# A change to a kernel

A Trainium2 kernel in Tile for eight cores. Each change is traced through the code before it is run; then its result is given, and at the end why.

## The inputs

From the reference program:

~~~python
kernel_name = 'mk_conv_preact_d2_conv_nchw64_a99eca'
~~~

The reference program's inputs, by name, type and shape, before any split over the cores:

~~~text
x: bfloat16 [8, 64, 128, 128]
L0_conv_ds_w3: bfloat16 [4, 64, 64, 3, 3]
L0_conv_ds_b3: bfloat16 [4, 64]
L0_conv_ds_w1: bfloat16 [4, 64, 64]
L0_conv_ds_b1: bfloat16 [4, 64]
L0_conv_kg_w1: bfloat16 [8, 16]
L0_conv_kg_b1: bfloat16 [8]
L0_conv_kg_w2: bfloat16 [144, 8]
L0_conv_kg_b2: bfloat16 [144]
L0_conv_lk_filter: bfloat16 [16, 16, 13, 13]
L0_conv_fus_w: bfloat16 [64, 64]
L0_conv_fus_b: bfloat16 [64]
L0_conv_fin_w: bfloat16 [64, 64]
L0_conv_fin_b: bfloat16 [64]
L1_conv_w3: bfloat16 [64, 64, 3, 3]
L1_conv_b3: bfloat16 [64]
L1_conv_w5: bfloat16 [64, 64, 5, 5]
L1_conv_b5: bfloat16 [64]
L1_conv_wr: bfloat16 [64, 10, 1, 1]
L1_conv_br: bfloat16 [64]
~~~

## The kernel

This version passes the check below. Parts that the changes do not touch are left out, as marked.

~~~python
import concourse.bass as bass
import concourse.tile as tile
from concourse import mybir
from concourse.libnrt import PhysicalAddress, logical_to_physical_core_id
from concourse.masks import make_identity
from concourse.replica_groups import get_dma_mask_from_physical
BF = mybir.dt.bfloat16
F32 = mybir.dt.float32
ALU = mybir.AluOpType
ACT = mybir.ActivationFunctionType
AX = mybir.AxisListType
ENG = mybir.EngineType
SZ = [128, 64, 32, 16]
DIL = [1, 5, 7, 9]
def input_shard_spec():
    return {"x": (("core_a", "core_b", "hbm"), None, None, None)}
def kernel(tc, ins, outs):
    nc = tc.nc
    out = outs[0]
    V, S, G, T = nc.vector, nc.scalar, nc.gpsimd, nc.tensor
    def stt(o, a, s, b, op0, op1):
        V.scalar_tensor_tensor(out=o, in0=a, scalar=s, in1=b, op0=op0, op1=op1)
# ... lines 23 to 27 left out
    ):
        def bank(dt=F32, n=512):
            return psa.tile([128, n], dt, tag="a", name="bank")
        def small(dt=F32, n=512):
            return psb.tile([128, n], dt, tag="b", name="small")
        X1s = keep.tile([128, 2, 8, 512], BF, name="X1s")
        XN2 = keep.tile([128, 68, 132], BF, name="XN2")
        W5T = cst.tile([128, 59, 64], BF, name="W5T")
        BIAS = cst.tile([128, 1], F32, name="BIAS")
        CB = cst.tile([128, 8], F32, name="CB")
        GM = cst.tile([128, 128], F32, name="GM")
        NHALF = cst.tile([128, 1], F32, name="NHALF")
        EPST = cst.tile([128, 2], F32, name="EPST")
        GMS = cst.tile([128, 128], F32, name="GMS")
        GMD = [cst.tile([128, 128], F32, name=f"GMD{k}") for k in range(2)]
        EPS = 1e-5
        def gn_finish(parts, name, after=None, mid=None):
            p = bank()
            for n, (m, t2) in enumerate(parts):
                T.matmul(p[:, 0:2], m, t2, start=(n == 0), stop=(n == len(parts) - 1))
            if after:
                after()
            g2 = cst.tile([128, 2], F32, name=name + "g2")
            V.tensor_tensor(out=g2[:], in0=p[:, 0:2], in1=EPST[:], op=ALU.add)
            nv = cst.tile([128, 1], F32, name=name + "nv")
            stt(nv[:], g2[:, 0:1], g2[:, 0:1], g2[:, 1:2], ALU.mult, ALU.subtract)
            V.tensor_scalar(out=nv[:], in0=nv[:], scalar1=-1.0, scalar2=EPS, op0=ALU.mult, op1=ALU.max)
            sc = cst.tile([128, 1], F32, name=name + "sc")
            G.tensor_tensor(out=sc[:], in0=nv[:], in1=NHALF[:], op=ALU.pow)
            if mid:
                mid()
            nb = cst.tile([128, 1], F32, name=name + "nb")
            stt(nb[:], g2[:, 0:1], -1.0, sc[:], ALU.mult, ALU.mult)
            return sc, nb
        with tc.sbuf_pool(name="l0", bufs=1) as l0:
            su_cm = tc.sbuf_pool(name="su", bufs=1)
            su = su_cm.__enter__()
            X = l0.tile([128, 64, 128], BF, name="X")
            XN = XN2[:, 1:67, 1:131]
            xv = ins["x"][0].rearrange("c (h r) w -> h c r w", h=2)
            w3r = su.tile([64, 4, 576], BF, name="w3r")
# ... lines 69 to 72 left out
            w1r = l0.tile([64, 4, 64], BF, name="w1r")
            lkl = su.tile([16, 16, 169], BF, name="lkl")
            vec = l0.tile([64, 24], BF, name="vec")
            wl5 = l0.tile([64, 1600], BF, name="wl5")
            wl3 = l0.tile([64, 576], BF, name="wl3")
            fus = su.tile([64, 64], BF, name="fus")
            fin = su.tile([64, 64], BF, name="fin")
            kg1T = l0.tile([16, 8], BF, name="kg1T")
            kgb1 = l0.tile([128, 8], BF, name="kgb1")
            kw2 = su.tile([16, 9, 8], BF, name="kw2")
            kb2 = su.tile([16, 9], BF, name="kb2")
# ... lines 84 to 102 left out
            I32 = l0.tile([128, 128], F32, name="I32")
            make_identity(nc, I32[:])
            I = l0.tile([128, 128], BF, name="I")
# ... lines 106 to 109 left out
            g32 = l0.tile([128, 32], F32, name="g32")
# ... lines 111 to 116 left out
            bm4 = l0.tile([128, 4], F32, name="bm4")
            V.tensor_reduce(out=bm4[:], in_=I32[:].rearrange("p (a q c) -> p q a c", a=2, q=4), axis=AX.XY, op=ALU.add)
            m16 = l0.tile([128, 16], F32, name="m16")
            V.tensor_reduce(out=m16[:], in_=I32[:].rearrange("p (a c) -> p c a", c=16), axis=AX.X, op=ALU.add)
            def warm(n):
                p = bank()
                for _ in range(n):
                    T.matmul(p[:], I[:], X[:, 0:4, :], start=True, stop=True)
            def run(g):
                for _ in g:
                    pass
            def zero(eng, t):
                eng.memset(t.rearrange("p a b -> p (a b)").bitcast(F32), 0.0)
# ... lines 130 to 133 left out
            XP = [None]
            R, F, RS = [], [], []
            for l in range(4):
                s, d = SZ[l], DIL[l]
                if l:
                    xp = l0.tile([128, s + 2 * d, s + 2 * d], BF, name=f"XP{l}")
                    XP.append(xp)
                r = l0.tile([128, s // 2, s + 4], BF, name=f"R{l}")
# ... lines 142 to 144 left out
                f = l0.tile([128, s // 2 + 6, s // 4 + 4], BF, name=f"F{l}")
                F.append(f)
                RS.append(l0.tile([128, 16], F32, name=f"RS{l}"))
            w3c = su.tile([64, 4, 9, 64], BF, name="w3c")
            W3T = l0.tile([128, 4, 9, 64], BF, name="W3T")
            Gt = su.tile([16, 22, 16, 16], BF, name="Gt")
            G.memset(Gt[:].rearrange("p a b c -> p (a b c)").bitcast(F32), 0.0)
            def w3copy(l):
                G.tensor_copy(w3c[:, l], w3r[:, l].rearrange("o (i t) -> o t i", t=9))
            def w3prep(l):
                p = small(BF, 576)
                for t in range(9):
                    for u in (0, 64):
                        T.transpose(p[u:u + 64, 64 * t:64 * t + 64], w3c[:, l, t], I[0:64, 0:64])
                S.activation(out=W3T[:, l], in_=p[:], func=ACT.Copy, scale=1.0 / 4 ** l)
            gd = l0.tile([128, 1], F32, name="gd")
            S.activation(out=gd[:], in_=NHALF[:], func=ACT.Gelu)
            dch, ach = [1, 2, 4, 6, 7], [0, 3, 5]
            st1 = l0.tile([128, 10, 6], F32, name="st1")
            sqa = l0.tile([128, 2, 3], F32, name="sqa")
# ... lines 165 to 168 left out
            for k, q in enumerate(ach):
                xs = X[:, 8 * q:8 * q + 8, :].rearrange("p a b -> p (a b)")
                j1 = su.tile([128, 1024], BF, tag="junk", name="junk", bufs=2)
                S.activation(out=j1[:], in_=xs, func=ACT.Copy, accum_out=sqa[:, 0, k:k + 1])
                j2 = su.tile([128, 1024], BF, tag="junk", name="junk", bufs=2)
# ... lines 174 to 179 left out
            LP = l0.tile([128, 20, 16, 16], BF, name="LP")
# ... lines 181 to 186 left out
            mv = l0.tile([128, 2], F32, name="mv")
            V.bn_aggr(out=mv[:], in_=st1[:])
            sq = l0.tile([128, 2], F32, name="sq")
# ... lines 190 to 193 left out
            def norm(eng, o, i, s, b):
                eng.tensor_scalar(out=o, in0=i, scalar1=s, scalar2=b, op0=ALU.mult, op1=ALU.add)
# ... lines 196 to 199 left out
            Vp = su.tile([128, 32, 128], BF, name="Vp")
            P1 = su.tile([128, 32, 64], BF, name="P1")
            V2 = su.tile([128, 16, 64], BF, name="V2")
            P2 = su.tile([128, 16, 32], BF, name="P2")
            V3 = su.tile([128, 8, 32], BF, name="V3")
            P3 = su.tile([128, 8, 16], BF, name="P3")
            def place(l, P):
                s, d = SZ[l], DIL[l]
                for r in range(2):
                    for h in range(2):
                        o = XP[l][64 * r:64 * r + 64, d + h * s // 2:d + h * s // 2 + s // 2, d:d + s]
                        V.tensor_copy(o, P[64 * h:64 * h + 64])
# ... lines 212 to 225 left out
            w3d = l0.tile([64, 9, 64], BF, name="w3d")
            G.tensor_copy(w3d[:], wl3[:].rearrange("o (i t) -> o t i", t=9))
            def pools():
                V.tensor_tensor(out=V2[:], in0=P1[:, 0::2, :], in1=P1[:, 1::2, :], op=ALU.add)
                V.tensor_tensor(out=P2[:], in0=V2[:, :, 0::2], in1=V2[:, :, 1::2], op=ALU.add)
                V.tensor_tensor(out=V3[:], in0=P2[:, 0::2, :], in1=P2[:, 1::2, :], op=ALU.add)
                V.tensor_tensor(out=P3[:], in0=V3[:, :, 0::2], in1=V3[:, :, 1::2], op=ALU.add)
                place(1, P1)
                place(2, P2)
                place(3, P3)
            DW = [None] * 4
            DB = [None] * 4
            D = [l0.tile([128, SZ[l] // 2 + 6, SZ[l] // 4 + 2], BF, name=f"D{l}") for l in range(2)]
# ... lines 239 to 296 left out
            def smallw():
# ... lines 298 to 302 left out
                W1P = l0.tile([128, 4, 2, 32], BF, name="W1P")
# ... lines 304 to 310 left out
                finT = l0.tile([64, 64], BF, name="finT")
                V.tensor_copy(finT[:], p[0:64, 0:64])
                yield
                p = small()
                T.matmul(p[0:64, 0:64], fus[:], finT[:], start=True, stop=True)
                FFT = l0.tile([64, 64], BF, name="FFT")
                FFi = l0.tile([64, 64], BF, name="FFi")
# ... lines 318 to 320 left out
                yield
                p = small()
                for l in range(4):
                    for u in (0, 64):
                        T.matmul(p[u:u + 64, 64 * l:64 * l + 64], w1r[:, l], FFi[:], start=True, stop=True)
                AT = l0.tile([128, 4, 64], BF, name="AT")
                V.tensor_copy(AT[:].rearrange("p l o -> p (l o)"), p[:, 0:256])
                yield
                p = small()
                sel8 = l0.tile([64, 8, 16], BF, name="sel8")
                V.tensor_copy(sel8[:], I[0:64, 0:16].unsqueeze(1).broadcast_to([64, 8, 16]))
                sel = sel8[:].rearrange("p a b -> p (a b)")
                T.matmul(p[:, 0:64], sel, FFT[:], start=True, stop=True)
                T.matmul(p[:, 64:68], sel, vec[:, 4:8], start=True, stop=True)
                FFA = l0.tile([128, 4, 64], BF, name="FFA")
                for q in range(4):
                    V.tensor_scalar(out=FFA[:, q, :], in0=p[:, 0:64], scalar1=bm4[:, q:q + 1], scalar2=None, op0=ALU.mult)
                b1F = l0.tile([128, 4], F32, name="b1F")
                V.tensor_copy(b1F[:], p[:, 64:68])
                yield
                bs = l0.tile([64, 2], BF, name="bs")
                V.tensor_scalar(out=bs[:, 0:1], in0=vec[:, 8:9], scalar1=4.0, scalar2=None, op0=ALU.mult)
                b1s = l0.tile([64, 1], F32, name="b1s")
                V.tensor_reduce(out=b1s[:], in_=vec[:, 4:8], axis=AX.X, op=ALU.add)
                V.tensor_copy(bs[:, 1:2], b1s[:])
                p = small()
                for u in (0, 64):
                    T.matmul(p[u:u + 64, 0:1], finT[:], bs[:, 0:1], start=True, stop=False)
                    T.matmul(p[u:u + 64, 0:1], FFi[:], bs[:, 1:2], start=False, stop=True)
                c0 = l0.tile([128, 1], F32, name="c0")
                V.tensor_tensor(out=c0[:], in0=vd[:, 9:10], in1=p[:, 0:1], op=ALU.add)
                yield
                p = small()
                for l in range(4):
                    for u in (0, 64):
                        T.matmul(p[u:u + 64, 8 * l:8 * l + 8], w1r[0:16, l], kg1T[:], start=True, stop=True)
                    T.matmul(p[:, 32 + 8 * l:40 + 8 * l], vec[0:16, 4 + l:5 + l].broadcast_to([16, 128]), kg1T[:], start=True, stop=True)
                WK = l0.tile([128, 4, 8], F32, name="WK")
                V.tensor_copy(WK[:].rearrange("p l h -> p (l h)"), p[:, 0:32])
                ck = l0.tile([128, 4, 8], F32, name="ck")
                V.tensor_tensor(out=ck[:], in0=p[:, 32:64].rearrange("p (l h) -> p l h", l=4), in1=kgb1[:].unsqueeze(1).broadcast_to([128, 4, 8]), op=ALU.add)
                box.update(dict(vd=vd, W1P=W1P, AT=AT, FFA=FFA, b1F=b1F, c0=c0, WK=WK, ck=ck))
            def biases():
                vd = box['vd']
                wsum = l0.tile([128, 1], F32, name="wsum")
                V.tensor_reduce(out=wsum[:], in_=vd[:, 14:23], axis=AX.X, op=ALU.add)
                stt(BIAS[:], vd[:, 13:14], vd[:, 11:12], vd[:, 12:13], ALU.mult, ALU.add)
                stt(BIAS[:], wsum[:], vd[:, 10:11], BIAS[:], ALU.mult, ALU.add)
                nb3 = l0.tile([128, 1], F32, name="nb3")
                V.tensor_scalar(out=nb3[:], in0=vd[:, 10:11], scalar1=-1.0, scalar2=None, op0=ALU.mult)
                wsm = l0.tile([128, 4], F32, name="wsm")
# ... lines 372 to 379 left out
            vd = box["vd"] = l0.tile([128, 24], F32, name="vd")
            def vdprep():
                p = small()
                for u in (0, 64):
                    T.matmul(p[u:u + 64, 0:23], I[0:64, 0:64], vec[:, 0:23], start=True, stop=True)
                V.tensor_copy(vd[:, 0:23], p[:, 0:23])
            LB = l0.tile([128, 7, 4, 2, 64], BF, name="LB")
            LW = l0.tile([128, 48, 9], F32, name="LW")
            LS = l0.tile([128, 7, 2, 128], BF, name="LS")
            def lkprep2():
                for by in range(7):
                    V.tensor_copy(LB[:, by].rearrange("p b o c -> p o b c"),
                                  LP[:, 2 * by:2 * by + 2].rearrange("p o (b x) c -> p o b (x c)", b=4))
                for b in range(3):
                    for bx in range(2):
                        V.tensor_copy(LW[:, 16 * b + 8 * bx:16 * b + 8 * bx + 8, :].rearrange("p (o x) t -> p o x t", o=2),
                                      LP[:, 14 + 2 * b:16 + 2 * b, 4 + 4 * bx:8 + 4 * bx, 0:9])
            def lkprep3():
                lv = LB[:].rearrange("p a (q b) o c -> p (a q) b (o c)", b=2)
                V.tensor_tensor(out=LS[:].rearrange("p a q m -> p (a q) m"), in0=lv[:, :, 0], in1=lv[:, :, 1], op=ALU.add)
            sg = smallw()
            def nx():
                next(sg, None)
            ns = [conv3(0, {(0, 5): vdprep, 1: nx, (2, 5): nx, 2: nx, (3, 5): nx, 3: nx, (4, 5): nx, 4: lambda: (nx(), pools()),
                            5: lambda: w3prep(1), 6: lambda: (w3prep(2), w3prep(3), lkprep2(), lkprep3())})]
            biases()
            W1P, AT, FFA, b1F, c0, WK, ck = (box[k] for k in ("W1P", "AT", "FFA", "b1F", "c0", "WK", "ck"))
            su_cm.__exit__(None, None, None)
            md_cm = tc.sbuf_pool(name="md", bufs=1)
            md = md_cm.__enter__()
            X1 = X
            def l1weights():
                accb = md.tile([64, 59, 64], BF, name="accb")
                acc = md.tile([64, 45, 64], F32, name="acc")
                S.activation(out=acc[:, 0:25], in_=wl5[:].rearrange("o (i t) -> o t i", t=25), func=ACT.Copy, scale=vd[0:64, 13:14])
                G.memset(acc[:, 25:45].rearrange("p a b -> p (a b)"), 0.0)
                w3q = w3d[:].rearrange("o (a b) i -> o a (b i)", a=3)
                av = acc[:, 0:25].rearrange("o (a b) i -> o a (b i)", a=5)
                nwr = md.tile([64, 9], F32, name="nwr")
                V.tensor_scalar(out=nwr[:], in0=vd[0:64, 14:23], scalar1=-1.0, scalar2=None, op0=ALU.mult)
                tmp = md.tile([64, 3, 64], F32, name="tmpw")
                def gacc(o, w, k):
                    G.tensor_scalar(out=tmp[:], in0=w, scalar1=nwr[:, k:k + 1], scalar2=None, op0=ALU.mult)
                    G.tensor_tensor(out=o, in0=o, in1=tmp[:], op=ALU.add)
                for sh in range(3):
                    b = 2 - sh
                    for base, ky, sw in ((25, 2, 2), (30, 0, 0)):
                        gacc(acc[:, base + b:base + b + 3], w3d[:, 3 * ky:3 * ky + 3], 3 * sh + sw)
                for sw in range(3):
                    a = 2 - sw
                    for base, kx, sh in ((35, 2, 2), (40, 0, 0)):
                        gacc(acc[:, base + a:base + a + 3], w3d[:, kx::3], 3 * sh + sw)
                for q, (tap, k) in enumerate(((8, 9), (6, 3), (2, 7), (0, 1))):
                    G.tensor_scalar(out=accb[:, 45 + q], in0=w3d[:, tap], scalar1=vd[0:64, 13 + k:14 + k], scalar2=None, op0=ALU.mult)
                G.tensor_copy(accb[:, 25:45], acc[:, 25:45])
                yield accb
                for sh in range(3):
                    for sw in range(3):
                        a, b = 2 - sw, 2 - sh
                        o = av[:, a:a + 3, 64 * b:64 * b + 192]
                        stt(o, w3q, vd[0:64, 14 + 3 * sh + sw:15 + 3 * sh + sw], o, ALU.mult, ALU.add)
                        yield
                am = acc[:, 0:25].rearrange("o (a b) i -> o a b i", a=5)
                bm = accb[:, 0:25].rearrange("o (a b) i -> o a b i", a=5)
                G.tensor_tensor(out=accb[:, 49:59].rearrange("o (a q) i -> o a q i", q=2), in0=am[:, :, 0:4:2], in1=am[:, :, 1:4:2], op=ALU.add)
                S.copy(bm[:, :, 0::2], am[:, :, 0::2])
                S.mul(bm[:, :, 1::2], am[:, :, 1::2], -1.0)
                yield
            def l1transposes(accb):
                for b0, b1 in ((0, 16), (16, 32), (48, 59), (32, 48)):
                    nt = b1 - b0
                    p = small(BF, 1024)
                    for t in range(b0, b0 + nt):
                        for u in (0, 64):
                            T.transpose(p[u:u + 64, 64 * (t - b0):64 * (t - b0) + 64], accb[:, t], I[0:64, 0:64])
                    if b0 == 48:
                        yield lambda: V.tensor_copy(W5T[:, 48:59, :].rearrange("p a b -> p (a b)"), p[:, 0:704])
                    else:
                        S.copy(W5T[:, b0:b1, :].rearrange("p a b -> p (a b)"), p[:, 0:64 * nt])
                        yield
            def dyn(levels):
                hds = {}
                rss, ps, hps = {}, {}, {}
                for l in levels:
                    rss[l] = md.tile([128, 1], F32, name=f"rs{l}")
                    V.tensor_reduce(out=rss[l][:], in_=RS[l][:, 0:ns[l]], axis=AX.X, op=ALU.add)
                yield
                p = small()
                for l in levels:
                    T.matmul(p[:, 8 * l:8 * l + 8], rss[l][:].broadcast_to([128, 128]), WK[:, l, :], start=True, stop=True)
                for l in levels:
                    hp = md.tile([128, 8], F32, name=f"hp{l}")
                    stt(hp[:], p[:, 8 * l:8 * l + 8], 1.0 / (SZ[l] * SZ[l]), ck[:, l, :], ALU.mult, ALU.add)
                    hds[l] = md.tile([128, 9], F32, name=f"hd{l}")
                    V.memset(hds[l][:, 8:9], 1.0)
# ... lines 475 to 477 left out
                def front(l):
                    pr = md.tile([128, 48, 9], F32, tag="pr", name="pr")
                    V.tensor_tensor(out=pr[:], in0=LW[:], in1=hds[l][:].unsqueeze(1).broadcast_to([128, 48, 9]), op=ALU.mult)
                    kt = md.tile([128, 48], F32, tag="kt", name="kt", bufs=2)
                    V.tensor_reduce(out=kt[:], in_=pr[:], axis=AX.X, op=ALU.add)
                    dms[l] = md.tile([128, 48, 16], BF, tag="dm", name="dm", bufs=2)
                    (V if len(levels) == 1 else G).tensor_tensor(out=dms[l][:], in0=kt[:].unsqueeze(2).broadcast_to([128, 48, 16]),
                                                                 in1=m16[:].unsqueeze(1).broadcast_to([128, 48, 16]), op=ALU.mult)
                def back(l):
                    dw = DW[l] = md.tile([128, 3, 2, 2, 64], BF, name=f"DW{l}")
                    V.tensor_tensor(out=dw[:].rearrange("p a b o c -> p a (b o c)"), in0=dms[l][:].rearrange("p (a b) c -> p a (b c)", a=3),
                                    in1=LB[:, 2:5, 1:3].rearrange("p a b o c -> p a (b o c)"), op=ALU.add)
                    if l < 2:
                        db = DB[l] = md.tile([128, 3, 2, 128], BF, name=f"DB{l}")
                        V.tensor_tensor(out=db[:], in0=dw[:].rearrange("p a b o c -> p a b (o c)"),
                                        in1=LB[:, 2:5, 0:4:3].rearrange("p a b o c -> p a b (o c)"), op=ALU.add)
# ... lines 494 to 499 left out
            LO = [None] + [md.tile([128, SZ[l] // 2, SZ[l] // 4], BF, name=f"LO{l}") for l in range(1, 4)]
            LO0 = {j0: md.tile([128, 2, jn, 32], BF, name=f"LO0_{j0}") for j0, jn in ((0, 16), (16, 8), (24, 8))}
            def lk(l, k=0, parts=1):
                s = SZ[l]
                nb = s // 4
                def rows(t, o):
                    if l:
                        return t[:, o:o + s // 2]
                    return t[:, o + 8 * k:o + 8 * k + 40].rearrange("p (a j) i -> p a j i", j=8)[:, 0::4]
                n_ = min(512, (s // 2) * nb)
                p = bank()
                order = [(by, bx) for by in range(7) for bx in range(4) if not (2 <= by <= 4 and 1 <= bx <= 2)]
                order += [(by, bx) for by in range(2, 5) for bx in range(1, 3)]
                for n, (by, bx) in enumerate(order):
                    if 2 <= by <= 4 and 1 <= bx <= 2:
                        w = DW[l][:, by - 2, bx - 1]
                    else:
                        w = LB[:, by, bx]
                    T.matmul(p[:, 0:n_], w.rearrange("p o c -> p (o c)"), rows(F[l], by)[..., bx:bx + nb],
                             start=(n == 0), stop=(n == 27))
                    if parts > 1 and n % (28 // parts) == 28 // parts - 1 and n < 27:
                        yield
                if l:
                    S.copy(LO[l][:].rearrange("p a b -> p (a b)"), p[:, 0:n_])
                else:
                    S.copy(rows(LO[l], 0), p[:, 0:n_].rearrange("p (a j i) -> p a j i", a=2, j=8))
                yield
            def lkw(l, j0=0, jn=16, every=99):
                s = SZ[l]
                nb = s // 4
                def rows(t, o):
                    if l:
                        return t[:, o:o + s // 2]
                    return t[:, o + j0:o + j0 + 32 + jn].rearrange("p (a j) i -> p a j i", j=jn)[:, 0::32 // jn]
                n_ = 32 * jn if l == 0 else 256
                view = "p (a j i) -> p a j i" if l == 0 else "p (j i) -> p j i"
                kw = dict(a=2, j=jn) if l == 0 else dict(i=nb // 2)
                isd = lambda by, q, m: 2 <= by <= 4 and (m == 1 or (m == 0 and q == 1) or (m == 2 and q == 0))
                tb = md.tile([128, 512], F32, tag="tb", name="tb", bufs=2)
                tv = tb[:, 0:n_].rearrange(view, **kw)
                lo = LO0[j0][:] if l == 0 else LO[l][:]
                taps = [(by, q) for by in range(7) for q in range(2)]
                acc = {m: bank() for m in (1, 0, 2)}
                seq = [(m, n, t) for m in (1, 0, 2) for n, t in enumerate([t for t in taps if not isd(*t, m)])]
                for m in (1, 0, 2):
                    dyt = [t for t in taps if isd(*t, m)]
                    seq += [(m, 14 - len(dyt) + n, t) for n, t in enumerate(dyt)]
                for cnt, (m, n, (by, q)) in enumerate(seq):
                    p = acc[m]
                    dy = isd(by, q, m)
                    if m == 1:
                        w = DB[l][:, by - 2, q] if dy else LS[:, by, q]
                        x = rows(F[l], by)[..., 2 * q + 1:2 * q + nb:2]
                    else:
                        w = (DW[l][:, by - 2, 1 - m // 2] if dy else LB[:, by, 2 * q + m // 2]).rearrange("p o c -> p (o c)")
                        x = rows(D[l], by)[..., 2 * q + m // 2:2 * q + m // 2 + nb - 1:2]
                    T.matmul(p[:, 0:n_], w, x, start=(n == 0), stop=(n == 13))
                    if n == 13:
                        pv = p[:, 0:n_].rearrange(view, **kw)
                        if m == 1:
                            S.copy(tb[:, 0:n_], p[:, 0:n_])
                        elif m == 0:
                            V.tensor_tensor(out=lo[..., 0::2], in0=tv, in1=pv, op=ALU.add)
                        else:
                            V.tensor_tensor(out=lo[..., 1::2], in0=tv, in1=pv, op=ALU.subtract)
                    if (cnt + 1) % every == 0:
                        yield
                yield
            Z = [None] * 4
            def lo_rows(l, r, c, j, jn):
                if l:
                    return LO[l][64 * r:64 * r + 64, j:j + jn, :]
                j -= 32 * c
                j0 = max(k for k in LO0 if k <= j)
                return LO0[j0][64 * r:64 * r + 64, c, j - j0:j - j0 + jn, :]
            def fuse(l, g, jn):
                s = SZ[l]
                ps = [bank(), bank()]
                def js(c):
                    return (32 * c if l == 0 else 0) + g * jn
                if l == 0:
                    T.matmul(ps[1][:], I[:], X[:, 8 * g:8 * g + 7:2, :], start=True, stop=False)
                for r in range(2):
                    for c in range(2):
                        T.matmul(ps[r][64 * c:64 * c + 64, 0:jn * s], AT[64 * r:64 * r + 64, l, :],
                                 R[l][64 * r:64 * r + 64, js(c):js(c) + jn, 2:2 + s], start=(l > 0 or r == 0), stop=False)
                if l < 3:
                    for r in range(2):
                        for c in range(2):
                            T.matmul(ps[r][64 * c:64 * c + 64, 0:jn * s], I[64 * r:64 * r + 64, 64 * r:64 * r + 64],
                                     Z[l + 1][64 * r:64 * r + 64, js(c):js(c) + jn, :].unsqueeze(3).broadcast_to([64, jn, s // 2, 2]),
                                     start=False, stop=False)
                for q in range(4):
                    ox = 3 - q
                    for r in range(2):
                        for c in range(2):
                            T.matmul(ps[r][64 * c:64 * c + 64, 0:jn * s].rearrange("p (j x) -> p j x", x=s)[:, :, ox::4], FFA[64 * r:64 * r + 64, q, :],
                                     lo_rows(l, r, c, js(c), jn), start=False, stop=(q == 3))
                return ps
            def zfuse(l):
                s = SZ[l]
                z = md.tile([128, s, s], BF, name=f"Z{l}")
                jn = min(s // 2, 512 // s)
                for g in range((s // 2) // jn):
                    ps = fuse(l, g, jn)
                    for r in range(2):
                        row0 = 2 * g * jn + 1 - r
                        o, i = z[:, row0:row0 + 2 * jn - 1:2, :], ps[r][:, 0:jn * s].rearrange("p (j x) -> p j x", x=s)
                        if r:
                            S.copy(o, i)
                        else:
                            V.tensor_copy(o, i)
                Z[l] = z
            DX = {0: keep.tile([128, 12, 132], BF, name="DX0")}
            def diff(g, r0, r1):
                if g not in DX:
                    DX[g] = stg.tile([128, 12, 132], BF, name="DX1") if g == 1 else DX[g - 2]
                V.tensor_tensor(out=DX[g][:, r0:r1, 0:131], in0=XN2[:, 8 * g + r0:8 * g + r1, 0:131],
                                in1=XN2[:, 8 * g + r0:8 * g + r1, 1:132], op=ALU.subtract)
            st2 = md.tile([128, 8, 6], F32, name="st2")
            s2 = md.tile([128, 2, 8], F32, name="s2")
            def bn(g):
                V.bn_stats(out=st2[:, g, :], in_=X1[:, 8 * g + 1:8 * g + 8:2, :])
            def final(g):
                ps = fuse(0, g, 4)
                if g == 7:
                    bn(6)
                o = X1[:, 8 * g + 1:8 * g + 8:2, :]
                stt(o, ps[0][:].rearrange("p (j x) -> p j x", x=128), c0[:], X[:, 8 * g + 1:8 * g + 8:2, :], ALU.add, ALU.add)
                if 0 < g < 7:
                    bn(g - 1)
                S.activation(out=X1[:, 8 * g:8 * g + 7:2, :], in_=ps[1][:].rearrange("p (j x) -> p j x", x=128), func=ACT.Identity,
                             bias=c0[:], accum_out=s2[:, 0, g:g + 1])
                jk = md.tile([128, 512], BF, tag="jk", name="jk", bufs=1)
                S.activation(out=jk[:], in_=ps[1][:], func=ACT.Square, bias=c0[:], accum_out=s2[:, 1, g:g + 1])
                for h in range(2):
                    for e in range(2):
                        nc.sync.dma_start(out=X1s[64 * e:64 * e + 64, h, g, :],
                                          in_=X1[64 * h:64 * h + 64, 8 * g + 4 * e:8 * g + 4 * e + 4, :].rearrange("p a b -> p (a b)"))
            f0 = fatt(0)
            d0 = dyn([0])
            ns.append(conv3(1, {0: lambda: (next(d0), next(f0), next(f0)), 1: lambda: (next(f0), next(f0))}))
            ns.append(conv3(2, {0: lambda: (next(d0), run(f0))}))
            f1 = fatt(1)
            next(f1)
            run(d0)
            ns.append(conv3(3))
            run(f1)
            d1 = dyn([3, 2, 1])
            a0 = lkw(0, 0, 16, 7)
            next(a0)
            run(fatt(2))
            run(fatt(3))
            next(d1)
            next(a0)
            next(a0)
            next(a0)
            next(d1)
            run(d1)
            lw = l1weights()
            accb = next(lw)
            run(a0)
            run(lk(3))
            run(lk(2))
            for _ in range(3):
                next(lw)
            run(lkw(1))
            zfuse(3)
            a1 = lkw(0, 16, 8, 7)
            next(a1)
            next(lw)
            zfuse(2)
            next(a1)
            next(lw)
            zfuse(1)
            final(0)
            next(lw)
            next(lw)
            next(a1)
            next(a1)
            final(1)
            next(lw)
            next(lw)
            run(a1)
            a2 = lkw(0, 24, 8, 7)
            for g in range(2, 5):
                final(g)
                if g == 2:
                    run(lw)
                next(a2)
                next(a2)
            run(a2)
            final(5)
            final(6)
            final(7)
            bn(7)
            lt = l1transposes(accb)
            next(lt)
            next(lt)
            mv2 = md.tile([128, 2], F32, name="mv2")
            V.bn_aggr(out=mv2[:], in_=st2[:])
            sq2 = md.tile([128, 2], F32, name="sq2")
            V.tensor_reduce(out=sq2[:], in_=s2[:], axis=AX.X, op=ALU.add)
            stt(mv2[:, 1:2], mv2[:, 0:1], mv2[:, 0:1], mv2[:, 1:2], ALU.mult, ALU.add)
            warm(6)
            ev = []
            sc2, nb2 = gn_finish([(GMS[:], sq2[:]), (GMD[1][:], mv2[:])], "gn2", lambda: (ev.append(next(lt)), warm(8)), lambda: (ev[0](), run(lt)))
            norm(V, XN2[64:128, 0:2, 2:130], X1[0:64, 62:64, :], sc2[0:64], nb2[0:64])
            norm(V, XN2[:, 2:12, 2:130], X1[:, 0:10, :], sc2[:], nb2[:])
            S.activation(out=XN2[:, 52:66, 2:130], in_=X1[:, 50:64, :], func=ACT.Identity, bias=nb2[:], scale=sc2[:])
            S.activation(out=XN2[0:64, 66:68, 2:130], in_=X1[64:128, 0:2, :], func=ACT.Identity, bias=nb2[64:128], scale=sc2[64:128])
            diff(0, 0, 10)
            for q0, q1 in ((10, 30), (30, 50)):
                norm(V, XN2[:, 2 + q0:2 + q1, 2:130], X1[:, q0:q1, :], sc2[:], nb2[:])
            diff(0, 10, 12)
            md_cm.__exit__(None, None, None)
        with tc.sbuf_pool(name="stg", bufs=1) as stg:
            def mm5(g, o, n, bb):
                ps, pb = [bank(), bank()], [bb(), bb()]
                N = 64 * n
                for m, k in ((0, 0), (1, 0), (2, 1)):
                    taps = [(ky, q) for ky in range(5) for q in range(3 - k)]
                    for t, (ky, q) in enumerate(taps):
                        if m == 0:
                            wt = 49 + 2 * ky + q if q < 2 else 5 * ky + 4
                        else:
                            wt = 5 * ky + 2 * q + k
                        for h in range(2):
                            for c in range(2):
                                r0 = 4 * c + o + ky
                                if m == 0:
                                    x = XN2[64 * h:64 * h + 64, 8 * g + r0:8 * g + r0 + n, 2 * q + 1:2 * q + 128:2]
                                else:
                                    x = DX[g][64 * h:64 * h + 64, r0:r0 + n, 2 * q + k:2 * q + k + 127:2]
                                T.matmul((ps if m else pb)[h][64 * c:64 * c + 64, N * (m // 2):N * (m // 2) + N], W5T[64 * h:64 * h + 64, wt, :], x,
                                         start=(t == 0), stop=(t == len(taps) - 1))
                    yield ps, pb
            def corrections():
                pc = [small(), small()]
                for h in range(2):
                    for sd in range(2):
                        for c in range(2):
                            corner = c == h
                            for t in range(5):
                                col = 2 if sd == 0 else 129
                                r0 = 4 * c + t
                                mv = v_rows(XN2, h, r0, col)
                                T.matmul(pc[h][64 * c:64 * c + 64, 32 * sd:32 * sd + 32], W5T[64 * h:64 * h + 64, 35 + 5 * sd + t, :], mv,
                                         start=(t == 0), stop=(t == 4 and not corner))
                            if corner:
                                n = 32 * sd + (0 if h == 0 else 31)
                                rr = 2 if h == 0 else 65
                                col = 2 if sd == 0 else 129
                                T.matmul(pc[h][64 * c:64 * c + 64, n:n + 1], W5T[64 * h:64 * h + 64, 45 + 2 * h + sd, :],
                                         XN2[64 * h:64 * h + 64, rr, col:col + 1], start=False, stop=True)
                for h in range(2):
                    rr = 2 if h == 0 else 65
                    for t in range(5):
                        T.matmul(pc[h][64 * h:64 * h + 64, 64:192], W5T[64 * h:64 * h + 64, 25 + 5 * h + t, :],
                                 XN2[64 * h:64 * h + 64, rr, t:t + 128], start=(t == 0), stop=(t == 4))
                xs = [X1s[:, h].rearrange("p g (r x) -> p (g r) x", x=128) for h in range(2)]
                for h in range(2):
                    for sd in range(2):
                        col = 127 * sd
                        stt(xs[h][:, :, col], pc[h][:, 32 * sd:32 * sd + 32], CB[:, 2 + sd:3 + sd], xs[h][:, :, col], ALU.add, ALU.add)
                def rowfix(h):
                    a = 64 * h
                    row = xs[h][a:a + 64, 31 * h, :]
                    stt(row, pc[h][a:a + 64, 64:192], CB[a:a + 64, h:h + 1], row, ALU.add, ALU.add)
                    for sd in range(2):
                        e = xs[h][a:a + 64, 31 * h, 127 * sd:127 * sd + 1]
                        V.tensor_scalar(out=e, in0=e, scalar1=CB[a:a + 64, 4 + 2 * h + sd:5 + 2 * h + sd], scalar2=None, op0=ALU.add)
                rowfix(0)
                return rowfix
            def v_rows(xn, h, r0, col):
                base = xn[64 * h:64 * h + 64, :, col]
                if r0 + 64 <= 68:
                    return base[:, r0:r0 + 64].rearrange("p (g r) -> p g r", r=8)[:, :, 0:4]
                lo = r0 - 4
                return base[:, lo:lo + 64].rearrange("p (g r) -> p g r", r=8)[:, :, 4:8]
            SUB = [(g, o, 2) for g in range(8) for o in (0, 2)]
            ST = [stg.tile([128, 8, 2, 128 * n], BF, name=f"ST{k}") for k, (g, o, n) in enumerate(SUB)]
            ov = out[:].rearrange("b c (h k e r) w -> e c b h k r w", h=2, k=8, e=2)
            with tc.collective(replica_groups=[list(range(8))], shared_outs=[s[:, 1:8] for s in ST], sems=len(SUB)) as cc:
                for k, (g, o, n) in enumerate(SUB):
                    mm = mm5(g, o, n, small if k > 1 else bank)
                    N = 64 * n
                    ps, pb = next(mm)
                    if k == 0:
                        run(mm)
                        rowfix = corrections()
                    tq = [stg.tile([128, 2 * N], F32, tag="tq", name="tq", bufs=4) for h in range(2)]
                    for h in range(2):
                        stt(tq[h][:].rearrange("p (x m) -> p x m", m=2), pb[h][:, 0:N].unsqueeze(2).broadcast_to([128, N, 2]), BIAS[:],
                            X1s[:, h, g, 128 * o:128 * o + 128 * n].rearrange("p (x m) -> p x m", m=2), ALU.add, ALU.add)
                    if g < 7:
                        diff(g + 1, 3 * o, 3 * o + 6)
                    run(mm)
                    for h in range(2):
                        V.tensor_tensor(out=ST[k][:, 0, h, :].rearrange("p (x m) -> p x m", m=2), in0=tq[h][:].rearrange("p (x m) -> p x m", m=2),
                                        in1=ps[h][:, 0:2 * N].rearrange("p (m x) -> p x m", m=2), op=ALU.add)
                    if k == 0:
                        rowfix(1)
                    ok = [[ov[e][:, :, h, g, o:o + n].rearrange("c b r w -> c b (r w)") for h in range(2)] for e in range(2)]
                    for arm in tc.SwitchCoreId([ENG.Pool, ENG.SP, ENG.Activation], n=128):
                        rank = arm.logical % 8
                        me = int(arm) % 128
                        root = logical_to_physical_core_id(arm.logical - rank, arm.node_id_4, trn_type="TRN2")
                        pa = PhysicalAddress.from_phys(root, node_id=arm.node_id_4)
                        if rank:
                            cc.remote_dma(ST[k][:, rank].rearrange("p h x -> p (h x)"), ST[k][:, 0].rearrange("p h x -> p (h x)"),
                                          remote_sem=cc.sems[k], pid=pa.pnc, routing_id=pa.rid, dma_engine_mask=get_dma_mask_from_physical(me, root))
                        else:
                            tot = 0
                            for r in range(1, 8):
                                src = logical_to_physical_core_id(arm.logical + r, arm.node_id_4, trn_type="TRN2")
                                tot += bin(get_dma_mask_from_physical(src, me)).count("1")
                            if k == 0:
                                cc.wait_entry_barrier(synchronizes=[s[:, 1:8] for s in ST])
                            cc.wait_inc(cc.sems[k], tot, acquire=[ST[k][:, 1:8]])
                            for e in range(2):
                                for h in range(2):
                                    (nc.sync, nc.scalar)[k % 2].dma_start(out=ok[e][h], in_=ST[k][64 * e:64 * e + 64, :, h])
        man.__exit__(None, None, None)
~~~

## The check

Each version is built for the chip and then run in the instruction-level simulator with its race detector on. The run must end, and the outputs must be finite and agree with the reference within bounds. A version can fail by a data race, a semaphore race, a deadlock, NaN or inf, wrong values, a read of memory that it has not written, or a refusal by the build. The simulator fills memory that was never written with NaN and refuses most reads of bytes that still belong to an earlier tile. Tile gives a tile its slot at its first write; tiles of one tag take their slots in the order in which the code first writes them, while other ready work may be reordered; a deadlock over slots is found when the kernel is built.

## Change 1, to the kernel above

~~~diff
--- before.py
+++ after.py
@@ -440,13 +440,11 @@
                         stt(o, w3q, vd[0:64, 14 + 3 * sh + sw:15 + 3 * sh + sw], o, ALU.mult, ALU.add)
                         yield
                 am = acc[:, 0:25].rearrange("o (a b) i -> o a b i", a=5)
-                bm = accb[:, 0:25].rearrange("o (a b) i -> o a b i", a=5)
                 G.tensor_tensor(out=accb[:, 49:59].rearrange("o (a q) i -> o a q i", q=2), in0=am[:, :, 0:4:2], in1=am[:, :, 1:4:2], op=ALU.add)
-                S.copy(bm[:, :, 0::2], am[:, :, 0::2])
-                S.mul(bm[:, :, 1::2], am[:, :, 1::2], -1.0)
+                S.copy(accb[:, 0:25], acc[:, 0:25])
                 yield
             def l1transposes(accb):
-                for b0, b1 in ((0, 16), (16, 32), (48, 59), (32, 48)):
+                for b0, b1 in ((0, 16), (16, 32), (32, 48), (48, 59)):
                     nt = b1 - b0
                     p = small(BF, 1024)
                     for t in range(b0, b0 + nt):
@@ -610,12 +608,6 @@
                         else:
                             V.tensor_copy(o, i)
                 Z[l] = z
-            DX = {0: keep.tile([128, 12, 132], BF, name="DX0")}
-            def diff(g, r0, r1):
-                if g not in DX:
-                    DX[g] = stg.tile([128, 12, 132], BF, name="DX1") if g == 1 else DX[g - 2]
-                V.tensor_tensor(out=DX[g][:, r0:r1, 0:131], in0=XN2[:, 8 * g + r0:8 * g + r1, 0:131],
-                                in1=XN2[:, 8 * g + r0:8 * g + r1, 1:132], op=ALU.subtract)
             st2 = md.tile([128, 8, 6], F32, name="st2")
             s2 = md.tile([128, 2, 8], F32, name="s2")
             def bn(g):
@@ -703,20 +695,33 @@
             stt(mv2[:, 1:2], mv2[:, 0:1], mv2[:, 0:1], mv2[:, 1:2], ALU.mult, ALU.add)
             warm(6)
             ev = []
-            sc2, nb2 = gn_finish([(GMS[:], sq2[:]), (GMD[1][:], mv2[:])], "gn2", lambda: (ev.append(next(lt)), warm(8)), lambda: (ev[0](), run(lt)))
+            sc2, nb2 = gn_finish([(GMS[:], sq2[:]), (GMD[1][:], mv2[:])], "gn2", lambda: (next(lt), ev.append(next(lt)), warm(6)), lambda: ev[0]())
             norm(V, XN2[64:128, 0:2, 2:130], X1[0:64, 62:64, :], sc2[0:64], nb2[0:64])
             norm(V, XN2[:, 2:12, 2:130], X1[:, 0:10, :], sc2[:], nb2[:])
             S.activation(out=XN2[:, 52:66, 2:130], in_=X1[:, 50:64, :], func=ACT.Identity, bias=nb2[:], scale=sc2[:])
             S.activation(out=XN2[0:64, 66:68, 2:130], in_=X1[64:128, 0:2, :], func=ACT.Identity, bias=nb2[64:128], scale=sc2[64:128])
-            diff(0, 0, 10)
             for q0, q1 in ((10, 30), (30, 50)):
                 norm(V, XN2[:, 2 + q0:2 + q1, 2:130], X1[:, q0:q1, :], sc2[:], nb2[:])
-            diff(0, 10, 12)
             md_cm.__exit__(None, None, None)
         with tc.sbuf_pool(name="stg", bufs=1) as stg:
-            def mm5(g, o, n, bb):
-                ps, pb = [bank(), bank()], [bb(), bb()]
-                N = 64 * n
+            DX = [stg.tile([128, 12, 132], BF, name=f"DX{k}") for k in range(2)]
+            def diff(g):
+                V.tensor_tensor(out=DX[g % 2][:, :, 0:131], in0=XN2[:, 8 * g:8 * g + 12, 0:131], in1=XN2[:, 8 * g:8 * g + 12, 1:132], op=ALU.subtract)
+            late = []
+            def mm5(g, o, n):
+                ps = [bank(), bank()]
+                for t in range(25):
+                    if t == 17 and o == 0:
+                        late.append(corrections())
+                    ky, kx = divmod(t, 5)
+                    for h in range(2):
+                        for c in range(2):
+                            r0 = 8 * g + 4 * c + o + ky
+                            T.matmul(ps[h][64 * c:64 * c + 64, 0:128 * n], W5T[64 * h:64 * h + 64, t, :],
+                                     XN2[64 * h:64 * h + 64, r0:r0 + n, kx:kx + 128], start=(t == 0), stop=(t == 24))
+                return ps
+            def mmw(g):
+                ps, pb = [bank(), bank()], small()
                 for m, k in ((0, 0), (1, 0), (2, 1)):
                     taps = [(ky, q) for ky in range(5) for q in range(3 - k)]
                     for t, (ky, q) in enumerate(taps):
@@ -726,13 +731,14 @@
                             wt = 5 * ky + 2 * q + k
                         for h in range(2):
                             for c in range(2):
-                                r0 = 4 * c + o + ky
+                                r0 = 4 * c + ky
                                 if m == 0:
-                                    x = XN2[64 * h:64 * h + 64, 8 * g + r0:8 * g + r0 + n, 2 * q + 1:2 * q + 128:2]
+                                    x = XN2[64 * h:64 * h + 64, 8 * g + r0:8 * g + r0 + 4, 2 * q + 1:2 * q + 128:2]
+                                    p = pb[64 * c:64 * c + 64, 256 * h:256 * h + 256]
                                 else:
-                                    x = DX[g][64 * h:64 * h + 64, r0:r0 + n, 2 * q + k:2 * q + k + 127:2]
-                                T.matmul((ps if m else pb)[h][64 * c:64 * c + 64, N * (m // 2):N * (m // 2) + N], W5T[64 * h:64 * h + 64, wt, :], x,
-                                         start=(t == 0), stop=(t == len(taps) - 1))
+                                    x = DX[g % 2][64 * h:64 * h + 64, r0:r0 + 4, 2 * q + k:2 * q + k + 127:2]
+                                    p = ps[h][64 * c:64 * c + 64, 256 * k:256 * k + 256]
+                                T.matmul(p, W5T[64 * h:64 * h + 64, wt, :], x, start=(t == 0), stop=(t == len(taps) - 1))
                     yield ps, pb
             def corrections():
                 pc = [small(), small()]
@@ -782,24 +788,29 @@
             ov = out[:].rearrange("b c (h k e r) w -> e c b h k r w", h=2, k=8, e=2)
             with tc.collective(replica_groups=[list(range(8))], shared_outs=[s[:, 1:8] for s in ST], sems=len(SUB)) as cc:
                 for k, (g, o, n) in enumerate(SUB):
-                    mm = mm5(g, o, n, small if k > 1 else bank)
-                    N = 64 * n
-                    ps, pb = next(mm)
-                    if k == 0:
-                        run(mm)
-                        rowfix = corrections()
-                    tq = [stg.tile([128, 2 * N], F32, tag="tq", name="tq", bufs=4) for h in range(2)]
-                    for h in range(2):
-                        stt(tq[h][:].rearrange("p (x m) -> p x m", m=2), pb[h][:, 0:N].unsqueeze(2).broadcast_to([128, N, 2]), BIAS[:],
-                            X1s[:, h, g, 128 * o:128 * o + 128 * n].rearrange("p (x m) -> p x m", m=2), ALU.add, ALU.add)
-                    if g < 7:
-                        diff(g + 1, 3 * o, 3 * o + 6)
-                    run(mm)
-                    for h in range(2):
-                        V.tensor_tensor(out=ST[k][:, 0, h, :].rearrange("p (x m) -> p x m", m=2), in0=tq[h][:].rearrange("p (x m) -> p x m", m=2),
-                                        in1=ps[h][:, 0:2 * N].rearrange("p (m x) -> p x m", m=2), op=ALU.add)
-                    if k == 0:
-                        rowfix(1)
+                    if g == 0:
+                        ps = mm5(g, o, n)
+                        for h in range(2):
+                            stt(ST[k][:, 0, h, :], ps[h][:, 0:128 * n], BIAS[:], X1s[:, h, g, 128 * o:128 * o + 128 * n], ALU.add, ALU.add)
+                        if k == 0:
+                            late[0](1)
+                        else:
+                            diff(1)
+                    else:
+                        if o == 0:
+                            mm = mmw(g)
+                            ps, pb = next(mm)
+                            tq = [stg.tile([128, 256, 2], F32, tag="tq", name="tq", bufs=2) for h in range(2)]
+                            for h in range(2):
+                                stt(tq[h][:], pb[:, 256 * h:256 * h + 256].unsqueeze(2).broadcast_to([128, 256, 2]), BIAS[:],
+                                    X1s[:, h, g].rearrange("p (x m) -> p x m", m=2), ALU.add, ALU.add)
+                            if g < 7:
+                                diff(g + 1)
+                            run(mm)
+                        for h in range(2):
+                            for m, op in ((0, ALU.add), (1, ALU.subtract)):
+                                V.tensor_tensor(out=ST[k][:, 0, h, m::2], in0=tq[h][:, 64 * o:64 * o + 128, m],
+                                                in1=ps[h][:, 256 * m + 64 * o:256 * m + 64 * o + 128], op=op)
                     ok = [[ov[e][:, :, h, g, o:o + n].rearrange("c b r w -> c b (r w)") for h in range(2)] for e in range(2)]
                     for arm in tc.SwitchCoreId([ENG.Pool, ENG.SP, ENG.Activation], n=128):
                         rank = arm.logical % 8
~~~

### Trace

1. The diff, hunk by hunk.
- `l1weights`: `bm` goes; one `S.copy(accb[:, 0:25], acc[:, 0:25])` replaces the copy and the `-1.0` mul, so odd-kx taps keep their sign.
- `l1transposes`: blocks now run (0,16), (16,32), (32,48), (48,59); tag "b".
- The old `DX`/`diff` go, with both `diff(0, ...)` calls.
- `gn_finish` callbacks: two `next(lt)` and `warm(6)` in `after`; `ev[0]()` in `mid`.
- `stg`: two DX tiles of [128,12,132], a whole-group `diff(g)`, and `late`.
- `mm5`: a plain 25-tap conv into two "a" banks, with `corrections()` called at t = 17.
- `mmw`: the three-product scheme over four rows, with `ps` in two "a" banks and `pb` in one "b" tile.
- Main loop: g = 0 uses `mm5`; g ≥ 1 uses `mmw` once per two k, with `tq` at bufs=2 and an add/subtract pair into `ST`.

2. Signs. For pixels 2x and 2x+1, P = Σ(w2q+w2q+1)·v[2x+2q+1] + w4·v[2x+5]. The even output is P + Σ w2q·D[2x+2q]. The odd output is P − Σ w2q+1·D[2x+2q+1], where D[j] = v[j] − v[j+1]. The old code negated odd weights and added. The new code keeps them and uses `(1, ALU.subtract)`, which is in0 − in1 = tq − ps. `accb[:, 49:59]` is formed from `acc`, which is unsigned in both versions. The signs agree, and `mm5` also needs positive weights.

3. Transposes. Does the late-bound `p` in the lambda name the right tile? The first two `next(lt)` take 0–32; in `after` the third takes 32–48 and copies it by `S.copy`, and the fourth yields the lambda with `p` on the 48–59 tile. The generator stays suspended there, so `p` is unchanged when `ev[0]()` copies 704 columns = 11·64. W5T 0..58 is fully written before `stg` opens.

4. `mm5` at g = 0. For k = 0, r0 = 4c + ky reaches 8, rows to 10; for k = 1, o = 2, r0 reaches 10, rows to 12. Columns kx:kx+128 end at 132, the width of XN2. The removed `diff` read columns 0..131 of the same rows, so they are written. The output is 256 columns per h in its own bank, and c selects partitions 0–63 or 64–127. For one h, start is issued once per quadrant. The stt into `ST[k][:, 0, h, :]` has one PSUM input, an SBUF pointer scalar and an SBUF input: legal.

5. `corrections()` in mid-group. At t = 17 it writes `pc`, two "b" tiles, which are other banks than `ps`, so the open groups keep their bits. Its stt and `rowfix(0)` update X1s before the stt of k = 0 is traced. `late[0](1)` touches row 31 of h = 1, which is g = 7, and precedes any read of g = 7. For k = 1, o = 2, so no second call occurs. The names `corrections` and `v_rows` are bound before the loop runs. This closes.

6. DX. `diff(1)` at k = 1 fills `DX[1]` for all 12 rows, columns 0..130. At g = 1, `mmw` reads r0 = 4c+ky up to 8, four rows, to row 12, and columns up to 4+126 = 130. Written first. `diff(2)` fills `DX[0]`; at g = 3, `DX[1]` is rewritten by `diff(3)` traced after the g = 1 reads. Tile's WAR tracking orders that. The last is `diff(7)` at g = 6.

7. Slots and space. `tq` is now 2 × 2048 bytes against 4 × 1024; the second DX adds as much as `keep` loses. For o = 2, `ps` and `tq` of the o = 0 trip are read again; the next `mmw` and the next `tq` are first written after those reads in code order, so no cycle of slots arises. Indices at o = 2: tq 128..255, ps 256m+128..256m+255, both inside.

8. `ps` in `mmw`. Bank h holds columns 0–255 for m = 1 and 256–511 for m = 2. The m = 1 loop ends, with its stop, before the first m = 2 start. That start clears written-bits only, not data, so the finished even sums stay readable.

9. `pb` in `mmw`. Now both h share one bank: `p = pb[64 * c:64 * c + 64, 256 * h:256 * h + 256]`, with `start=(t == 0)`, loops t outside h outside c. Is any start issued while another group is open in the same bank and quadrants? First trip, g = 1, m = 0, t = 0:
- h=0, c=0, start: partitions 0–63, columns 0–255; bits set there.
- h=0, c=1, start: partitions 64–127, columns 0–255.
- h=1, c=0, start: partitions 0–63, columns 256–511. The Trainium skill's PSUM page states that a first matmul clears the whole 2 KiB bank over the quadrants written, so bits of columns 0–255 on partitions 0–63 become clear.
- h=1, c=1, start: the same on partitions 64–127.

At t = 1, h = 0, start is False and the bits are clear, so the matmul overwrites the t = 0 product instead of adding. From t = 2 to t = 14 it accumulates. For h = 1 nothing clears afterwards, so its 15 taps are complete.

10. Effect. For every g from 1 to 7, the h = 0 half loses the tap ky = 0, q = 0, weight index 49 (w0+w1 of the top kernel row), in both pixels of each pair. All values stay finite. `tq` carries P into `ST`, and the root sends the result to `out`. The old form gave each h its own tile, so no interleaved start hit another open group.

11. A second question on `pb`: h picks SBUF partitions 0–63 or 64–127 for both operands, so h = 0 and h = 1 are different row tiles writing one bank and quadrant. The Trainium skill's PSUM page says such writes may collide, and software must keep them apart. No wait lies between the two matmuls, and queue order alone does not cover row tiles. This is a real hazard on the chip, and a detector that models row tiles would report it before the outputs are compared. It depends on overlap, unlike step 9.

12. Weighing. Signs, transposes, DX and slots close. On a chip, by the PSUM page, step 9 is certain on every schedule: a missing tap over 7/8 of the rows of half the image. Step 11 is the competing failure, possible rather than certain. The forecast is finite but wrong values, with a bank conflict as the alternative.

Verdict before the run: it gives wrong values (chance of passing: 4 in 100).

### Result

The version failed with a data race.

~~~text
concourse.bass_interp.WorkerRaceCondition: Worker process crashed during simulation: 1 (exit code 1), 2 (exit code 1), 3 (exit code 1), 4 (exit code 1), 5 (exit code 1), 6 (exit code 1), 7 (exit code 1), 8 (exit code 1)
Worker 1 raised bass_rust.PsumBankConflict: PSUM bank conflict (core 0): PE WRITE(small_2837) and the earlier PE WRITE(small_2837) both use PSUM bank 6, partitions 0-31, and nothing orders them: the earlier instruction is PE instruction #3158 and engine PE is only synchronized with PE instructions through #2892. PSUM collision: two Tensor Engine matmuls from different row tiles (stationary operands at SBUF partitions 0 and 64, tiling mode 64x64) write the same PSUM bank quadrant (partitions 0-63 and 0-63) without ordering. The PE array runs different row tiles of one tiling mode concurrently;  [cut]
Prior Instruction I-2838 :  PE Matmult wait:S[DVE_88]>=208 out=[dt.float32@small_2837_set:[[512, 64], [1, 256]]] in=[dt.bfloat16@XN2_107_set+1057:[[8976, 64], [132, 4], [2, 64]], dt.bfloat16@W5T_108_set+3136:[[3776, 64], [1, 64]]] start_tensor_calc=True stop_tensor_calc=False tile_size=(64, 64) tile_position=(0, 0) ldweights=False  layer=timed_kernel
Current Instruction I-2840 :  PE Matmult out=[dt.float32@small_2837_set+256:[[512, 64], [1, 256]]] in=[dt.bfloat16@XN2_107_set+575521:[[8976, 64], [132, 4], [2, 64]], dt.bfloat16@W5T_108_set+244800:[[3776, 64], [1, 64]]] start_tensor_calc=True stop_tensor_calc=False tile_size=(64, 64) tile_position=(64, 0) ldweights=False  layer=timed_kernel
Prior Instruction Traceback:
File "kernel.py", line 802, in kernel
ps, pb = next(mm)
File "kernel.py", line 741, in mmw
T.matmul(p, W5T[64 * h:64 * h + 64, wt, :], x, start=(t == 0), stop=(t == len(taps) - 1))
~~~

## Trying a fix

Step 11 found this race, and step 9 the lost tap on the same tile. In the message, I-2838 (h = 0, tile_position (0, 0)) and I-2840 (h = 1, tile_position (64, 0)) both write small_2837, bank 6. Each h needs its own `pb` tile.

~~~diff
--- before.py
+++ after.py
@@ -722,5 +722,5 @@
                 return ps
             def mmw(g):
-                ps, pb = [bank(), bank()], small()
+                ps, pb = [bank(), bank()], [small(), small()]
                 for m, k in ((0, 0), (1, 0), (2, 1)):
                     taps = [(ky, q) for ky in range(5) for q in range(3 - k)]
@@ -735,5 +735,5 @@
                                 if m == 0:
                                     x = XN2[64 * h:64 * h + 64, 8 * g + r0:8 * g + r0 + 4, 2 * q + 1:2 * q + 128:2]
-                                    p = pb[64 * c:64 * c + 64, 256 * h:256 * h + 256]
+                                    p = pb[h][64 * c:64 * c + 64, 0:256]
                                 else:
                                     x = DX[g % 2][64 * h:64 * h + 64, r0:r0 + 4, 2 * q + k:2 * q + k + 127:2]
@@ -803,5 +803,5 @@
                             tq = [stg.tile([128, 256, 2], F32, tag="tq", name="tq", bufs=2) for h in range(2)]
                             for h in range(2):
-                                stt(tq[h][:], pb[:, 256 * h:256 * h + 256].unsqueeze(2).broadcast_to([128, 256, 2]), BIAS[:],
+                                stt(tq[h][:], pb[h][:, 0:256].unsqueeze(2).broadcast_to([128, 256, 2]), BIAS[:],
                                     X1s[:, h, g].rearrange("p (x m) -> p x m", m=2), ALU.add, ALU.add)
                             if g < 7:
~~~

Each bank then takes writes of one row tile, and no start clears another open group's bits. The risk is slots of tag "b": two are live at once, as in `corrections()` and the old loop, and both are read by the `tq` stt before the next group writes. SBUF totals stay as they were. The regrouped indices and signs recount correctly, so a pass is likely, short of a fault that the race hid. Chance of passing: 90 in 100.

The patched version passed the check.

The patched version passes, so no unordered pair is left that the detector reports; it was not run on a chip. The patch cures the fault, since each bank of `pb` now takes one row tile. It gives up only the packing of both halves into one bank: a group holds two tag "b" tiles again. The lost tap of step 9 was never observed; the same hunks remove it, and no run tested them apart.

## Why change 1 failed

The Trainium skill's PSUM page gives the rule: row tiles of one mode can run at the same time, so software must order their writes to one bank and quadrant. Before the change `[bb(), bb()]` gave each h its own tile.

A chip would be harmed: the page measured error 1004 for such writes at four or more fp32 columns, and these write 256.

The trace in hindsight. Step 12 went wrong: "Step 11 is the competing failure, possible rather than certain." Step 11 had the right pair and rule, then let it count for less than step 9 because it depends on overlap. The detector asks whether anything orders the two writes, and step 11 itself found no wait between them. The run stopped at the later matmul of the pair, before any output was compared.

Step 6 has a slip: it puts `diff(3)` at g = 3, but `diff(g + 1)` issues it in the g = 2 trip, still after the g = 1 reads, so its conclusion stands. Step 8 holds: the m = 2 start only clears bits, and both m share one h, so no row tiles mix in `ps`. The patched version has neither fault of steps 9 and 11.

To carry over. When a change packs two accumulators into one PSUM bank, check which SBUF partitions feed each: matmuls from different row tiles of one tiling mode into one bank and quadrant with no wait or explicit drain between them are a conflict, met before any wrong sum is compared.
